# A change to a kernel

A Trainium2 kernel in Tile. Each change is traced through the code before it is run; then its result is given, and at the end why.

## The kernel

This version passes the check below. Parts that the changes do not touch are left out, as marked.

~~~python
from contextlib import ExitStack
import concourse.bass as bass
import concourse.tile as tile
from concourse import mybir
from concourse.masks import make_identity
from concourse._compat import with_exitstack
F32 = mybir.dt.float32
BF = mybir.dt.bfloat16
I32 = mybir.dt.int32
AF = mybir.ActivationFunctionType
ALU = mybir.AluOpType
AX = mybir.AxisListType
PSUM = bass.MemoryType.PSUM
# ... lines 14 to 34 left out
):
    nc = tc.nc
    P = 128
    N, D = x.shape
    E, A = edge_attr.shape
    L, R = weights.shape[:2]
    NT = (N + P - 1) // P
    NP = NT * P
    K = R * NP
# ... lines 44 to 46 left out
    S = P - 1
# ... lines 48 to 52 left out
    DC = D // P
    NB = (R + 1) * DC
    const = ctx.enter_context(tc.tile_pool(name="const", bufs=1))
# ... lines 56 to 58 left out
    sums = dram.tile([K, D], F32, name="sums")
# ... lines 60 to 67 left out
    ident = const.tile([P, P], F32, name="ident")
# ... lines 69 to 72 left out
    nc.gpsimd.iota(iota_f, pattern=[[1, P]], base=0, channel_multiplier=0,
                   allow_small_or_imprecise_dtypes=True)
    rel = const.tile([P, P], F32, name="rel")
    nc.gpsimd.iota(rel, pattern=[[1, P]], base=0, channel_multiplier=-1,
                   allow_small_or_imprecise_dtypes=True)
    row_f = const.tile([P, 1], F32, name="row_f")
    nc.gpsimd.iota(row_f, pattern=[[1, 1]], base=0, channel_multiplier=1,
                   allow_small_or_imprecise_dtypes=True)
    before = const.tile([P, P], F32, name="before")
    nc.vector.tensor_scalar(before, rel, 0.0, None, op0=ALU.is_gt)
    after = const.tile([P, P], F32, name="after")
    nc.vector.tensor_scalar(after, rel, 0.0, None, op0=ALU.is_lt)
# ... lines 85 to 90 left out
    ew_sb = const.tile([A1, D], F32, name="ew_sb")
# ... lines 92 to 103 left out
    GA = 8
    with tc.tile_pool(name="keys", bufs=1) as keys, tc.tile_pool(name="hot", bufs=3) as hot, \
            tc.tile_pool(name="hist", bufs=1, space=PSUM) as hist_p:
# ... lines 107 to 142 left out
        nc.gpsimd.iota(iota_b, pattern=[[1, iota_b.shape[1]]], base=0, channel_multiplier=0,
                       allow_small_or_imprecise_dtypes=True)
# ... lines 145 to 176 left out
        nc.tensor.matmul(first_p, before, count, start=True, stop=False)
# ... lines 178 to 181 left out
        nc.tensor.matmul(used_p, ident, first, start=True, stop=False, skip_group_check=True)
# ... lines 183 to 185 left out
        with tc.tile_pool(name="rank", bufs=3) as rank, \
                tc.tile_pool(name="rank_p", bufs=2, space=PSUM) as rank_p:
# ... lines 188 to 204 left out
                    same = rank.tile([EP, 4, P], BF, name="same")
# ... lines 206 to 235 left out
    with tc.tile_pool(name="prep1", bufs=1) as prep1, tc.tile_pool(name="prep", bufs=3) as prep, \
            tc.tile_pool(name="prep_p", bufs=2, space=PSUM) as prep_p:
# ... lines 238 to 270 left out
        done = prep1.tile([P, 1], F32, name="done")
        nc.vector.tensor_scalar(done, row_f, 0.0, None, op0=ALU.is_gt)
        for c0 in range(0, T, 200):
            c1 = min(T, c0 + 200)
            to_p = prep_p.tile([P, 200, 2], F32, name="to_p")
            for t0 in range(c0, c1, 4):
                h = min(4, c1 - t0)
                oh = prep.tile([P, 4, P], F32, name="oh_seg")
# ... lines 279 to 292 left out
    edge = ctx.enter_context(tc.tile_pool(name="edge", bufs=3))
    wpool = ctx.enter_context(tc.tile_pool(name="wpool", bufs=1))
    node = ctx.enter_context(tc.tile_pool(name="node", bufs=1))
    eps = const.tile([P, 1], F32, name="eps")
    nc.vector.memset(eps, EPS)
    def edge_phase(l, x_rows, readers):
        with tc.tile_pool(name=f"edge_p{l}", bufs=3, space=PSUM) as edge_p:
            last, puts = None, []
            for t0 in range(0, T, 2):
                if t0 % GA == 0:
                    g = min(GA, T - t0)
                    at = edge.tile([A1, GA, P], F32, name="at", bufs=2)
# ... lines 305 to 314 left out
                oh = edge.tile([P, 2, P], F32, name="oh")
# ... lines 316 to 345 left out
    def node_phase(l, w_sb, x_in, x_out, puts):
        loads = []
        rows = sums.rearrange("(r c p) d -> c p r d", r=R, p=P)
        with tc.tile_pool(name=f"node_p{l}", bufs=2, space=PSUM) as node_p:
            for c in range(NT):
                n = P if c < NT - 1 else NLAST
                h = node.tile([P, R, D], F32, name="h", bufs=2)
                loads.append(nc.sync.dma_start(h, rows[c]))
                after_all(loads[-1], puts)
                hs = node.tile([P, R, D], F32, name="hs")
                nc.vector.tensor_mul(hs, h, inv[:, c::NT, None].to_broadcast([P, R, D]))
                t_p = node_p.tile([P, NB, P], F32, name="t_p")
                for k in range(NB):
                    r, d = divmod(k, DC)
                    block = hs[:, r, d * P:(d + 1) * P] if r < R else x_in[:, c, d * P:(d + 1) * P]
                    nc.tensor.transpose(t_p[:, k, :], block, ident)
                t_s = node.tile([P, NB, P], F32, name="t_s")
                nc.scalar.activation(t_s[:, :NB // 2], t_p[:, :NB // 2], AF.Copy)
# ... lines 364 to 368 left out
                nc.vector.scalar_tensor_tensor(x_sb[:, c, :], o_p, 0.0, x_in[:, c, :],
                                               op0=ALU.max, op1=ALU.add)
# ... lines 371 to 373 left out
                y = node.tile([P, D], F32, name="y")
                nc.vector.tensor_add(y, x_sb[:, c, :], x0[:, c, :])
                stats = node.tile([P, nc.vector.BN_STATS_DIM], F32, name="stats")
                nc.vector.bn_stats(stats, y)
                mv = node.tile([P, nc.vector.BN_AGGR_DIM], F32, name="mv")
                nc.vector.bn_aggr(mv, stats)
                std = node.tile([P, 1], F32, name="std")
                nc.scalar.activation(std, mv[:, 1:2], AF.Sqrt, bias=eps)
                rstd = node.tile([P, 1], F32, name="rstd")
                nc.vector.reciprocal(rstd, std)
                o_s = node.tile([P, D], F32, name="o_s", bufs=2)
# ... lines 385 to 393 left out
def ordered_path(ctx, tc, x, attr_laid, A, weights, roots, biases, edge_w, edge_b, out, src, src_i, seg, place_i, consts, x_root,
                 first_rows, nodes, meta, flag, keep, filled, ready_ats):
    nc = tc.nc
    P = 128
    N, D = x.shape
    E = src.shape[0]
    L, R = weights.shape[:2]
# ... lines 401 to 403 left out
    U = T // 2
    assert OCT * A == P
    DC = D // P
    WK = R * WIN
    AHEAD = 10
    Z, last = zone_of(N, E), last_pairs(N, E)
    ZU = first_zone(N, E)
    lots = lots_of(N)
    classes = R * NT
    node_i, next_i = nodes
    order, _, _, least, most = schedule(N, E, 1, 0)
    reach = []
    for u, (lo, hi) in enumerate(zip(least, most)):
        if u < order[0]:
            reach.append((ASIDE + lo, ASIDE + hi))
        elif lo // RING == hi // RING:
            reach.append((lo % RING, hi % RING))
        else:
            reach.append((0, RING - 1))
    ident, ones, iota_w = consts
    dram = ctx.enter_context(tc.tile_pool(name="dram_o", bufs=1, space=DRAM))
    x_mid = [dram.tile([N + P, D], F32, name=f"x_mid{l}") for l in range(L - 1)]
    ew_all = [dram.tile([P, 4 * D], F32, name=f"ew_all{q}") for q in range(-(-U // 2))]
    oh_all = [dram.tile([P, 4 * WK], BF, name=f"oh_all{q}") for q in range(-(-U // 2))]
    table = dram.tile([(classes + 2 * Z) * P, D + 2], F32, name="zone_table")
    big = ctx.enter_context(tc.tile_pool(name="big", bufs=1))
    only = ExitStack()
    early_pool = only.enter_context(tc.tile_pool(name="first", bufs=1, side="right"))
    ew_sb, bias, seed = staged(x_root)
    blank = early_pool.tile([P, D + 2], F32, name="blank")
    x_all = big.tile([P, NT, D], F32, name="x_all")
    acc = big.tile([P, DC + 1, R, ASIDE + 2 * P + WIN], F32, name="acc")
    inv = big.tile([P, NT, R], F32, name="inv")
    zero, eps, full_ones = filled
    def zero_acc(n0, n1):
        nc.scalar.activation(acc[:, :, :, n0:n1], zero[:, :, None, None].to_broadcast([P, DC + 1, R, n1 - n0]), AF.Copy)
    zero_acc(P, 3 * P)
    zero_at = {0: (3 * P, 4 * P), 2: (ASIDE, ASIDE + P), 4: (ASIDE + P, ASIDE + 2 * P + WIN), 6: (4 * P, 5 * P),
               8: (5 * P, 6 * P), 10: (6 * P, 7 * P), 12: (7 * P, 8 * P), 14: (0, P), 16: (RING, ASIDE)}
    nc.vector.memset(x_all[:, NT - 1, :], 0.0)
    def zero_rows():
        for rows_of in x_mid:
            nc.sync.dma_start(rows_of[N - P:N, :], x_all[:, NT - 1, :])
    src_r = big.tile(list(src_i.shape), I32, name="src_r")
    src_e = big.tile([P, 2 * EARLY], I32, name="src_e")
    came = big.tile([P, 2 * EARLY, P], F32, name="came")
    came_i = came.bitcast(I32)
    edge = ctx.enter_context(tc.tile_pool(name="edge", bufs=2))
    all_rows = big.tile([P, ROWS, 2, 2, D + 1], F32, name="xs")
    nc.gpsimd.memset(all_rows.rearrange("p n k i d -> p (n k i) d")[:, :, D:], 1.0)
    rooms = [all_rows[:, n] for n in range(ROWS)]
    wpool = ctx.enter_context(tc.tile_pool(name="wpool", bufs=1))
    o_pool = ctx.enter_context(tc.tile_pool(name="o_p", bufs=1, space=PSUM))
    r_pool = ctx.enter_context(tc.tile_pool(name="r_p", bufs=1, space=PSUM))
# ... lines 458 to 464 left out
    def load_root(l):
        r_sb = wpool.tile([P, DC, D], F32, name="r_sb")
# ... lines 467 to 470 left out
    def load_at(g):
        if g in ready_ats:
            return ready_ats.pop(g)
        at = early_pool.tile([P, GROUP // 2, P], F32, name="at", bufs=2)
        nc.sync.dma_start(at.rearrange("p q e -> p (q e)"), attr_laid[g])
        return at
    def load_one_at(q):
        at = early_pool.tile([P, P], F32, name="at_q", bufs=2)
        j = q % (GROUP // 2)
        nc.sync.dma_start(at, attr_laid[2 * q // GROUP][:, j * P:(j + 1) * P])
        return at
    zt = 2 * Z
# ... lines 483 to 489 left out
    before = early_pool.tile([P, P], BF, name="before")
# ... lines 491 to 494 left out
    while len(sort_at) <= -(-zt // 3):
# ... lines 496 to 498 left out
    def sort_begin():
        mine = src_i[:, :zt]
        nc.gpsimd.iota(iota_c, pattern=[[1, classes]], base=0, channel_multiplier=0, allow_small_or_imprecise_dtypes=True)
        nc.vector.tensor_scalar(slot_i, mine, 7, None, op0=ALU.arith_shift_right)
        nc.vector.tensor_copy(class_f, slot_i)
        for r in range(1, R):
            nc.vector.tensor_scalar(rank, seg[:, :zt], r * WIN - 0.5, float(NT), op0=ALU.is_gt, op1=ALU.mult)
# ... lines 506 to 510 left out
        nc.gpsimd.iota(aside, pattern=[[P, 3 * SETTLE]], base=classes * P, channel_multiplier=1,
                       allow_small_or_imprecise_dtypes=True)
# ... lines 513 to 575 left out
        to, of, here, back = ((src_r, src_i, N - P, N), (src_e, mine, N - 2 * P, N - P))[k // 4]
# ... lines 577 to 600 left out
    def open_late():
        nonlocal late_pool, ident_b
        only.close()
        late_pool = ctx.enter_context(tc.tile_pool(name="late", bufs=1, side="right", reuse_waits="tile"))
        ident_b = late_pool.tile([P, P], BF, name="ident_b")
        nc.vector.tensor_copy(ident_b, ident)
    def layer(l, r_sb, b_sb, ats, early, ready, pools):
        h_pool = pools.enter_context(tc.tile_pool(name="h_p", bufs=2, space=PSUM))
        ew_pool = pools.enter_context(tc.tile_pool(name="ew_p", bufs=OCT // 2, space=PSUM))
# ... lines 610 to 621 left out
        CH = DC + 1 if l == 0 else DC
        xs, ew_ps, ohs, h_ps, h_ss, o_ps, rs = {}, {}, {}, {}, {}, {}, {}
        x0s, mvs, oh_bs, t_ss, places = {}, {}, {}, {}, []
        r_next, ats_next, early_next = (None, None), {}, {}
        at_qs, wide = {}, {}
        seen, h_bank, hot, waiting, summed = [0], {}, {}, [], {}
        (ew_ss, oh_ls, zone), ready_next = ready, ({}, {}, {})
# ... lines 629 to 651 left out
        def behind(got, u, i):
            tc.add_manual_dep(got.ins, summed[u, i].ins.name, mybir.DependencyInfo(
# ... lines 654 to 656 left out
        def scatter():
            if waiting:
                there, q, k, i = waiting.pop(0)
# ... lines 660 to 664 left out
                tc.declare_no_dep(put.ins, group="zone", reason="each edge has a row of its own")
                tc.add_to_no_dep_group("zone", put.ins)
        def pairs_of(q):
            return range((tiles_of(q) + 1) // 2)
        def tiles_of(q):
            return lots[q - ZU // 2][2] if 2 * q >= ZU else 2 * min(2, U - 2 * q)
        def rows_of(u, i):
            return xs[u // 2][:, u % 2, i, :]
        def load_ew(q, into=None):
            if q in ew_ss:
                return
            if 2 * q >= ZU:
                there = zone[q] = late_pool.tile([P, 2, 2, D + 2], F32, name="zone", bufs=2)
                xs[q] = there[:, :, :, :D]
                r, b, n = lots[q - ZU // 2]
                t = r * NT + b
                nc.sync.dma_start(there.rearrange("p k i w -> p (k i) w")[:, :n],
# ... lines 682 to 687 left out
        def load_oh(q, into=None):
# ... lines 689 to 692 left out
            into[q] = late_pool.tile([P, 4, WK], BF, name="oh_l", bufs=3)
            nc.sync.dma_start(into[q][:, :n].rearrange("p t w -> p (t w)"), oh_all[q][:, :n * WK])
        def keep_ew(q):
            n = len(pairs_of(q))
            if 2 * q < Z:
                there = early_pool.tile([P, 2, 2, D + 2], F32, name="keep", bufs=KEEP)
                nc.scalar.activation(there[:, :, :, :D], ew_ps[q], AF.Copy)
                nc.vector.tensor_copy(there[:, :, :, D:], meta[:, 4 * q:4 * q + 4, :].rearrange("p (k i) w -> p k i w", k=2))
                waiting.extend((there, q, k, i) for k in range(2) for i in range(2))
                return
            ew_s = early_pool.tile([P, 2, 2, D + 2], F32, name="keep", bufs=KEEP).rearrange("p k i w -> p (k i w)")
            ew_s = ew_s[:, :4 * D].rearrange("p (k i d) -> p k i d", k=2, i=2)
            nc.scalar.activation(ew_s[:, :n], ew_ps[q][:, :n], AF.Copy)
            nc.sync.dma_start(ew_all[q][:, :n * 2 * D], ew_s[:, :n].rearrange("p k i d -> p (k i d)"))
        def seed_ew(q):
            n = len(pairs_of(q))
            ew_ps[q] = ew_pool.tile([P, 2, 2, D], F32, name="ew_p")
            if 2 * q >= ZU:
                row_in = zone[q].bitcast(BF).rearrange("p k i w -> p (k i) w")
                for i in range(tiles_of(q)):
                    nc.tensor.matmul(ew_ps[q][:, 0].rearrange("p i d -> p (i d)")[:, i * P:(i + 1) * P],
                                     row_in[:, i, 2 * D + 3:2 * D + 4].to_broadcast([P, P]), ident_b,
                                     start=(i == 0), stop=(i == tiles_of(q) - 1), skip_group_check=True)
                return
            if l > 0:
                nc.scalar.activation(ew_ps[q][:, :n], ew_ss[q][:, :n], AF.Copy)
                return
            if len(ew_ps) > OCT // 2:
                nc.scalar.activation(ew_ps[q][:, :n], seed[:, None, None, :].to_broadcast([P, n, 2, D]), AF.Copy)
        def choose(q):
            n = tiles_of(q)
            hot[q] = late_pool.tile([P, 4, P], F32, name="hot", bufs=2)
            nc.vector.tensor_scalar(hot[q][:, :n].rearrange("p i e -> p (i e)"),
                                    ew_ps[q][:, 0].rearrange("p i d -> p (i d)")[:, :n * P],
                                    node_i[:, 0:1], None, op0=ALU.is_equal)
        def expand(q):
            _, b, n = lots[q - ZU // 2]
            for i in range(n):
                nc.tensor.matmul(ew_ps[q][:, i // 2, i % 2, :], hot[q][:, i, :], x_all[:, b + i, :],
                                 start=(i % 2 == 0), stop=(i % 2 == 1 or i == n - 1), skip_group_check=True)
        def make_ew(q):
            n = len(pairs_of(q))
            at = at_qs[q] if 2 * q < order[0] else ats[2 * q // GROUP][:, q % (GROUP // 2), :]
            done = seen[0]
            seen[0] += n
            for k in range(max(0, min(n, OCT - done))):
                nc.tensor.matmul(ew_ps[q][:, k].rearrange("p i d -> p (i d)"), full_ones[:PARTS, :],
                                 bias.rearrange("p i d -> p (i d)"), start=True, stop=False)
            for k in range(n):
                half = slice(k * 2 * A, (k + 1) * 2 * A)
                nc.tensor.matmul(ew_ps[q][:, k].rearrange("p i d -> p (i d)"), at[half, :],
                                 ew_sb[half].rearrange("p i d -> p (i d)"), start=False, stop=True,
                                 skip_group_check=done + k >= OCT)
        def gather_early(p):
            u = order[p]
            if first_of(p, 2):
                early_next[u // 2] = room(rooms)[:, :, :, :D]
            gather_pair(nc, early_next[u // 2], x_mid[l][:N, :], src_e, u, order[0], hold=hold_early)
        def complete(q):
            for k in pairs_of(q):
                rest = (r_pool if k else o_pool).tile([P, 2, D], F32, name="r_p" if k else "o_p")
                for i in range(2):
                    nc.tensor.matmul(rest[:, i, :], came[:, 4 * q + 2 * k + i - 2 * order[0], :], x_all[:, 1, :],
                                     start=True, stop=True)
                nc.vector.tensor_add(xs[q][:, k], rest, xs[q][:, k])
        def weigh(q, pairs=None):
            pairs = pairs_of(q) if pairs is None else pairs
            n = 1 if tiles_of(q) == 1 else 2
            there = xs[q][:, pairs.start:pairs.stop, :n]
            nc.vector.tensor_mul(there, ew_ps[q][:, pairs.start:pairs.stop, :n], there)
            nc.scalar.activation(there, there, AF.Relu)
        def weigh_last(q, k):
            for i in range(2):
                there = xs[q][:, k, i, :]
                nc.vector.tensor_mul(there, ew_ps[q][:, k, i, :], there)
                nc.scalar.activation(there, there, AF.Relu)
        def one_hot(q):
            ohs[q] = edge.tile([P, 4, WK], F32, name="oh", bufs=3)
            n = tiles_of(q)
            if q in oh_ls:
                nc.scalar.activation(ohs[q][:, :n], oh_ls[q][:, :n], AF.Copy)
                return
            for i in reversed(range(n)):
                at = zone[q][:, i // 2, i % 2, D:D + 1] if q in zone else seg[:, 4 * q + i:4 * q + i + 1]
                nc.vector.tensor_scalar(ohs[q][:, i, :], iota_w[:, :, :WIN], at, None, op0=ALU.is_equal)
            if l == 0:
                oh_bs[q] = early_pool.tile([P, 4, WK], BF, name="oh_b", bufs=3)
                nc.scalar.activation(oh_bs[q][:, :n], ohs[q][:, :n], AF.Copy)
                if 2 * q >= Z:
                    nc.sync.dma_start(oh_all[q][:, :n * WK], oh_bs[q][:, :n].rearrange("p t w -> p (t w)"))
        def reduce(u):
            span = span_of[u]
            bank, part = banks[span]
            first = opens(u) and part == 0
            if first:
                h_bank[bank] = h_pool.tile([P, 4 * P], F32, name="h_p")
            if opens(u):
                h_ps[span] = h_bank[bank][:, part * D:] if share > 1 else h_bank[bank]
            h_p = h_ps[span]
            n = min(2, tiles_of(u // 2))
            if turned(span, last):
                for i in range(n):
                    t = u % 2 * 2 + i
                    if l == 0 and u // 2 in wide:
                        summed[u, i] = nc.tensor.matmul(h_p[:WK, :D + 1], ohs[u // 2][:, t, :], wide[u // 2][:, u % 2, i, :],
                                         start=(i == 0 and first), stop=(i == n - 1 and closes(u)), skip_group_check=True)
                        continue
                    summed[u, i] = nc.tensor.matmul(h_p[:WK, :D], ohs[u // 2][:, t, :], rows_of(u, i),
                                     start=(i == 0 and first), stop=(i == n - 1 and closes(u)), skip_group_check=True)
                    if l == 0:
                        summed[u, i] = nc.tensor.matmul(h_p[:WK, D:D + 1], oh_bs[u // 2][:, t, :], full_ones[:, 0:1],
                                         start=False, stop=(i == n - 1 and closes(u)), skip_group_check=True)
                return
            for i in range(n):
                for d in range(CH):
                    summed[u, i] = nc.tensor.matmul(h_p[:, d * WK:(d + 1) * WK],
                                     rows_of(u, i)[:, d * P:(d + 1) * P] if d < DC else full_ones,
                                     (ohs if d < DC else oh_bs)[u // 2][:, u % 2 * 2 + i, :],
                                     start=(i == 0 and d == 0 and first), stop=(i == n - 1 and closes(u)), skip_group_check=True)
        def take(span):
            n = D + 1 if l == 0 else D
            h_ss[span] = edge.tile([P, D + 1], F32, name="h_s", bufs=4)
            nc.scalar.activation(h_ss[span][:WK, :n], h_ps[span][:WK, :n], AF.Copy)
        def turn(span):
            for d in range(DC):
                nc.tensor.transpose(h_ps[span][:, d * WK:(d + 1) * WK], h_ss[span][:WK, d * P:(d + 1) * P], ident[:WK, :WK])
            if l == 0:
                nc.tensor.matmul(h_ps[span][:, DC * WK:(DC + 1) * WK], h_ss[span][:WK, D:D + 1].to_broadcast([WK, P]),
                                 ident[:WK, :WK], start=True, stop=True)
        def add(span):
            u = span[0]
            if u >= ZU:
                r = lots[u // 2 - ZU // 2][0]
                there = acc[:, :DC, r, ASIDE:ASIDE + WK]
                nc.vector.tensor_tensor(there, h_ps[span][:, :DC * WK].rearrange("p (c w) -> p c w", c=DC), there, op=ALU.add)
                return
            if u < Z:
                _, alone = nc.values_load_multi_w_load_instructions(
                    place_i[0:1, u:u + 1], engines=[mybir.EngineType.DVE], min_val=0,
                    max_val=ASIDE + 2 * P - 1, skip_runtime_bounds_check_because="it is a place in acc")
                at_place = alone[0]
            else:
                if places[:1] != [u // 8]:
                    u0 = u // 8 * 8
                    _, loaded = nc.values_load_multi_w_load_instructions(
                        place_i[0:1, u0:min(u0 + 8, U)], engines=[mybir.EngineType.DVE], min_val=0,
                        max_val=ASIDE + 2 * P - 1, skip_runtime_bounds_check_because="it is a place in acc")
                    places[:] = [u // 8, *loaded]
                at_place = places[1 + u % 8]
            place = nc.s_assert_within(at_place, *reach[u],
                                       skip_runtime_bounds_check_because="it is a place in acc")
            there = acc[:, :CH, :, bass.ds(place, WIN)]
            nc.vector.tensor_tensor(there, h_ps[span][:, :CH * WK].rearrange("p (c r w) -> p c r w", c=CH, r=R), there, op=ALU.add)
        def root_turn(c):
            rs[c] = r_pool.tile([P, 2, DC * P], F32, name="r_p")
            for d in range(DC):
                nc.tensor.transpose(rs[c][:, 0, d * P:(d + 1) * P], x_all[:, c, d * P:(d + 1) * P], ident)
        def root_turned(c):
            t_ss[c] = edge.tile([P, DC, P], F32, name="t_s", bufs=1)
            nc.scalar.activation(t_ss[c], rs[c][:, 0, :], AF.Copy)
        def root_mul(c):
            for d in range(DC):
                nc.tensor.matmul(rs[c][:, 1, :], t_ss[c][:, d, :], r_sb[:, d, :], start=(d == 0), stop=(d == DC - 1))
# ... lines 856 to 859 left out
        def node_mul(c, part):
# ... lines 861 to 864 left out
            for j, r in enumerate(parts_of(c)[part]):
                for d in range(DC):
                    nc.tensor.matmul(o_p[:n, j, :], acc[:, d, r, slot:slot + n], w_sb[:, r * DC + d, :],
                                     start=(d == 0), stop=(d == DC - 1))
            if l == 0 and part == 0:
                for r in range(R):
                    nc.tensor.transpose(o_p[:n, 1, r:r + 1], acc[0:1, DC, r, slot:slot + n], ident[0:1, 0:1])
        def slot_of(c):
            return c % (RING // P) * P if c > 1 else ASIDE + c * P
        def move():
            there = acc[:, :CH, :, ASIDE + P:ASIDE + 2 * P]
            nc.vector.tensor_add(there, there, acc[:, :CH, :, P:2 * P])
        def wrap():
            nc.vector.tensor_add(acc[:, :CH, :, :WIN], acc[:, :CH, :, :WIN], acc[:, :CH, :, RING:ASIDE])
        def clear(slot):
            nc.scalar.activation(acc[:, :CH, :, slot:slot + P],
                                 zero[:, :, None, None].to_broadcast([P, CH, R, P]), AF.Copy)
            if slot == 0:
                nc.scalar.activation(acc[:, :CH, :, RING:ASIDE], zero[:, :, None, None].to_broadcast([P, CH, R, WIN]),
                                     AF.Copy)
        def node_end(c, part):
# ... lines 886 to 891 left out
            for j, r in enumerate(parts_of(c)[part]):
                nc.vector.scalar_tensor_tensor(root, o_p[:n, j, :], inv[:n, c, r:r + 1], root, op0=ALU.mult, op1=ALU.add)
            if part < len(parts_of(c)) - 1:
                return
            nc.vector.scalar_tensor_tensor(x_all[:n, c, :], root, 0.0, x_all[:n, c, :], op0=ALU.max, op1=ALU.add)
# ... lines 897 to 900 left out
            stats = edge.tile([P, nc.vector.BN_STATS_DIM], F32, name="stats")
# ... lines 902 to 951 left out
        for it in range(-11, max(starts) + 8):
# ... lines 953 to 1018 left out
            for span in add_at.get(it, ()):
                add(span)
# ... lines 1021 to 1035 left out
            if pair(WEIGH + 2) is not None and first_of(it + WEIGH + 2, 2) and pair(WEIGH + 2) >= ZU:
# ... lines 1037 to 1057 left out
        assert not waiting
# ... lines 1059 to 1064 left out
WIN = 40
GAP = 8
RING = 1024
ASIDE = RING + WIN
ROOTS = 21
GROUP = 8
ROWS = 8
OCT = 4
PARTS = 3
FIRST = 6
# ... lines 1075 to 1081 left out
KEEP = 3
CLEARS = 21
CLEAR_EVERY = 5
FIND_AT = 240
FIND_EVERY = 2
SORT_AT = 4
SORT_EVERY = 6
ZONE_AT = 114
ZONE_SPACE = 7.1
MIDDLE_AT = 12
LOT_AT = 8
LOT_SPACE = 4.5
LOT_MORE = 0.04
QUICK = 5
STAGED = 4
LOT = 4
FILLED = 32
SETTLE = 4
WEIGH = 2
ASTRAY = 1024
def zone_of(N, E):
    P = 128
    U = -(-E // (2 * P))
    node = lambda e: N * min(1.0, e / E) ** 2
    v = 2
    while v < U and node(2 * P * (v + 2)) * (1 + 6 / (2 * P * (v + 2)) ** 0.5) + 2 <= 3 * WIN:
        v += 2
    return v
def last_pairs(N, E):
    P = 128
    return -(-int(E * (P / N) ** 0.5 + ASTRAY / 2) // (4 * P)) * 2
def first_pairs(N, E):
    P = 128
    return int((E * (2 * P / N) ** 0.5 - ASTRAY / 2) / (4 * P)) * 2
def first_zone(N, E):
    return -(-E // (2 * 128 * GROUP)) * GROUP
def lots_of(N):
    blocks = -(-N // 128)
    return [(r, b, min(LOT, blocks - b)) for b in range(0, blocks, LOT) for r in range(3)]
def zone_pairs(N, E):
    ZU = first_zone(N, E)
    return [(ZU + 2 * j, ZU + 2 * j + (n + 1) // 2) for j, (_, _, n) in enumerate(lots_of(N))]
def places_of(N, E):
    K = first_pairs(N, E)
    quads = [K + ZONE_AT + int(ZONE_SPACE * j) for j in range(zone_of(N, E) // 2)]
    lots = [K + LOT_AT + int(LOT_SPACE * j + LOT_MORE * j * j) for j in range(len(lots_of(N)))]
    return [w + w % 2 for w in quads], [w + w % 2 for w in lots], K + MIDDLE_AT
def spans_of(N, E):
    P = 128
    U = -(-E // (2 * P))
    K = first_pairs(N, E)
    Z = zone_of(N, E)
    last = last_pairs(N, E)
    quads, lots, middle = places_of(N, E)
    stops = {K, last, last + 5, middle, *quads, *lots}
    node = lambda e: N * min(1.0, e / E) ** 2
    spans, u = [(v, v + 2) for v in range(0, Z, 2)], Z
    while u < U:
        v = u + 1
        while v < U and v not in stops:
            wide = node(2 * P * (v + 1)) - node(2 * P * u)
            if wide + 2 + 3 * wide / (2 * P * (v + 1 - u)) ** 0.5 > WIN:
# ... lines 1144 to 1151 left out
def turned(span, last):
    return span[0] != last and span[1] > span[0] + 1
def order_of(N, E, l):
    U = -(-E // 256)
    K = first_pairs(N, E)
    Z = zone_of(N, E)
    last = last_pairs(N, E)
    opening = [u for u, _ in spans_of(N, E) if u % 2 == 0 and u >= K]
    order = list(range(K, U)) + list(range(K - 1, last - 1, -1))
    where = lambda w: order.index(min(u for u in opening if u >= w))
    quads, lots, middle = places_of(N, E)
    if l == 0:
        for w, u in zip(quads, range(0, Z, 2)):
            at = where(w)
            order[at:at] = (u, u + 1)
    else:
        for w, (u, v) in zip(lots, zone_pairs(N, E)):
            at = where(w)
            order[at:at] = range(u, v)
    at = where(middle)
    order[at:at] = range(last - 1, Z - 1, -1)
    return order
def stages(N, E, share, l):
    order = order_of(N, E, l)
    last = last_pairs(N, E)
    at = {u: p for p, u in enumerate(order)}
    spans = sorted(spans_in(N, E, l), key=lambda s: min(at[s[0]], at[s[1] - 1]))
    opens = [min(at[u], at[v - 1]) for u, v in spans]
    closes = [max(at[u], at[v - 1]) for u, v in spans]
# ... lines 1181 to 1188 left out
    for k, group in enumerate(groups):
        done = closes[group[-1]]
# ... lines 1191 to 1208 left out
def schedule(N, E, share, l):
    P = 128
    U = -(-E // (2 * P))
    NT = -(-N // P)
    K = first_pairs(N, E)
# ... lines 1214 to 1217 left out
    done = []
    for c in range(NT):
        edges = E * min(1.0, (P * (c + 1) / N) ** 0.5)
        u = U if c == NT - 1 else min(U, -(-int(edges) // (2 * P)) + 4)
        done.append(max(added[s] for s in spans if K <= s[0] < U and (s[0] < u or s[0] == K)))
    node = lambda e: int(N * min(1.0, max(0.0, e / E)) ** 2)
    least = [node(2 * P * u - ASTRAY) for u in range(U)]
    most = [node(2 * P * u + ASTRAY) for u in range(U)]
    for u in range(last, U):
        least[u] = max(least[u], P)
    moved = done[1] + 1
# ... lines 1229 to 1231 left out
    for c in range(2, NT):
        if starts[0] is None and ready <= max(done[c] + 2, step + 4):
            step = starts[0] = max(ready, step + 4)
        apart = 2 if c > NT - QUICK and step == starts[c - 1] else 4
        step = starts[c] = max(done[c] + paces(c, NT), step + apart)
# ... lines 1237 to 1239 left out
    for s in spans:
        u, p = s[0], added[s]
        if u >= U:
            assert p <= starts[0]
        elif u >= K:
            assert all(p <= starts[c] or least[u] >= P * (c + 1) for c in range(2, NT))
            assert p <= moved or least[u] >= 2 * P
            assert all(p < starts[c] or least[u] >= P * c for c in range(8, NT, 8))
            for b in range(RING // P + 1, (most[u] + WIN - 1) // P + 1):
                assert (moved + 2 if b - RING // P == 1 else starts[b - RING // P] + 4) < p
        else:
            assert most[u] <= 2 * P and p <= starts[1] and (p <= starts[0] or u >= last)
# ... lines 1252 to 1256 left out
    D = x_root.shape[2]
# ... lines 1258 to 1272 left out
def kernel_body(ctx, tc, x, src, dst, edge_attr, edge_type, weights, roots, biases, edge_w,
                            edge_b, attr_laid, src_laid, dst_laid, type_laid, out):
    nc = tc.nc
    P = 128
    N, D = x.shape
    E = src.shape[0]
    NT = (N + P - 1) // P
    TC = src_laid.shape[1]
    T = (E + P - 1) // P
    T -= T % -2
    U = T // 2
    WK = 3 * WIN
    K = schedule(N, E, 1, 0)[0][0]
    keep = ctx.enter_context(tc.tile_pool(name="keep", bufs=1))
    ident = keep.tile([P, P], F32, name="ident_o")
    make_identity(nc, ident)
    ones = keep.tile([1, P], F32, name="ones_o")
    nc.vector.memset(ones, 1.0)
    filled = []
    for name, width, value, kind in (("zero_o", 1, 0.0, F32), ("eps", 1, EPS, F32), ("full_ones", P, 1.0, BF)):
        filled.append(keep.tile([P, width], kind, name=name))
        nc.vector.memset(filled[-1], value)
    iota_w = keep.tile([P, WK // WIN, WIN + GAP], F32, name="iota_w")
    nc.gpsimd.iota(iota_w, pattern=[[WIN, WK // WIN], [1, WIN + GAP]], base=0, channel_multiplier=0,
                   allow_small_or_imprecise_dtypes=True)
    node_i = keep.tile([P, 1], F32, name="node_i")
    nc.gpsimd.iota(node_i, pattern=[[0, 1]], base=0, channel_multiplier=1, allow_small_or_imprecise_dtypes=True)
    src_i = keep.tile([P, TC], I32, name="src_io")
    seg = keep.tile([P, TC], F32, name="seg_o")
    src_f = keep.tile([P, 2 * FIRST], I32, name="src_f")
    place_i = keep.tile([1, U], I32, name="place_i")
    flag = keep.tile([1, 1], I32, name="flag")
    meta = keep.tile([P, 2 * zone_of(N, E), 2], F32, name="meta")
    next_i = keep.tile([P, 1], F32, name="next_i")
    nc.vector.tensor_scalar(next_i, node_i, float(P), None, op0=ALU.add)
    x_root = keep.tile([P, ROOTS, D], F32, name="x_root")
    with tc.tile_pool(name="look", bufs=1) as look, tc.tile_pool(name="look_p", bufs=2, space=PSUM) as look_p, \
            tc.manual_schedule():
        nc.sync.dma_start(src_f, src_laid[:, 2 * K:2 * (K + FIRST)])
# ... lines 1312 to 1317 left out
        for j in range(2):
            there = x_root[:, 2 * FIRST + 2 * j:2 * FIRST + 2 * j + 2, :].rearrange("p i (h e) -> p (i h) e", e=P)
            nc.sync.dma_start(there.rearrange("p q e -> p (q e)"), attr_laid[K // GROUP + j])
            ready_ats[K // GROUP + j] = there
        ew_sb, bias, seed = staged(x_root)
        A = edge_w.shape[0]
        nc.scalar.dma_start(seed, edge_b[None, :].to_broadcast([P, D]))
        nc.vector.memset(ew_sb, 0.0)
        for j in range(OCT):
            nc.scalar.dma_start(ew_sb[j * A:(j + 1) * A, j % 2, :], edge_w)
        limits = look.tile([1, 2, U], F32, name="limits")
        nc.gpsimd.iota(limits, pattern=[[2 * ASTRAY, 2], [2 * P, U]], base=-ASTRAY, channel_multiplier=0,
# ... lines 1330 to 1337 left out
        for u in schedule(N, E, 1, 0)[0][:FIRST]:
# ... lines 1339 to 1341 left out
            gather_pair(nc, first_rows[u // 2], x, src_f, u, K)
        dst_t = look.tile([P, TC], F32, name="dst_t")
        nc.vector.tensor_copy(dst_t, dst_raw)
        base = look.tile([1, U], F32, name="base")
        nc.vector.tensor_scalar(base, dst_t[0:1, 0:2 * U:2], float(N - 1), 0.0, op0=ALU.min, op1=ALU.max)
        base_g = look.tile([1, U], F32, name="base_g")
        nc.vector.tensor_copy(base_g, base)
        Z, last = zone_of(N, E), last_pairs(N, E)
        nc.vector.tensor_copy(base_g[:, 1:Z:2], base[:, 0:Z:2])
# ... lines 1351 to 1353 left out
        runs = []
        for u, v in spans_of(N, E)[Z // 2:]:
# ... lines 1356 to 1359 left out
        for u, n, k in runs:
            if n > 1:
                there = base_g[:, u:u + n * k].rearrange("p (k n) -> p k n", n=n)
                first = base[:, u:u + n * k].rearrange("p (k n) -> p k n", n=n)[:, :, 0:1]
                nc.vector.tensor_copy(there[:, :, 1:], first.to_broadcast([1, k, n - 1]))
        base_p = look_p.tile([P, 512], F32, name="base_p", bufs=1)
        nc.tensor.matmul(base_p[:, :U], ones, base_g, start=True, stop=True)
        nc.vector.tensor_sub(limits[:, 0, :], limits[:, 0, :], base)
        nc.vector.scalar_tensor_tensor(limits[:, 1, :], base, 0.01, limits[:, 1, :], op0=ALU.add, op1=ALU.subtract)
# ... lines 1369 to 1374 left out
        tiles, rest = divmod(E, P)
        nc.vector.tensor_reduce(ends[:, 0:1], off[:, :tiles], AX.X, ALU.max)
        nc.vector.tensor_reduce(ends[:, 2:3], off[:, :tiles], AX.X, ALU.min)
        if rest:
            nc.vector.tensor_copy(ends[:rest, 3:4], off[:rest, tiles:tiles + 1])
            nc.vector.tensor_copy(ends[:rest, 1:2], ends[:rest, 3:4])
            nc.vector.tensor_tensor(ends[:rest, 2:3], ends[:rest, 2:3], ends[:rest, 3:4], op=ALU.min)
        beyond = look.tile([P, 1], F32, name="beyond")
        nc.vector.tensor_tensor(beyond, ends[:, 0:1], ends[:, 1:2], op=ALU.max)
        nc.vector.tensor_scalar(beyond, beyond, float(1 - WIN), None, op0=ALU.add)
        nc.vector.scalar_tensor_tensor(beyond, ends[:, 2:3], -1.0, beyond, op0=ALU.mult, op1=ALU.max)
        tail = look.tile([P, 1], F32, name="tail")
        for u, v, nodes in ((0, Z, WK), (Z, K, 2 * P)):
            nc.vector.tensor_reduce(tail, dst_t[:, 2 * u:2 * v], AX.X, ALU.max)
            nc.vector.scalar_tensor_tensor(beyond, tail, float(1 - nodes), beyond, op0=ALU.add, op1=ALU.max)
        beyond_p = look_p.tile([1, P], F32, name="beyond_p", bufs=1)
        nc.tensor.transpose(beyond_p, beyond, ident)
        worst = look.tile([1, 1], F32, name="worst")
        nc.vector.tensor_reduce(worst, beyond_p, AX.X, ALU.max)
        nc.vector.tensor_tensor(worst, worst, astray, op=ALU.max)
        nc.vector.tensor_scalar(flag, worst, 0.0, None, op0=ALU.is_gt)
        left = look.tile([P, D], F32, name="left")
        is_row = look.tile([P, PARTS], F32, name="is_row")
        part = look.tile([P, D], BF, name="part")
        rows_of = look.tile([P, D], F32, name="rows_of")
        for k in range(PARTS):
            rest_of = left if k else seed
            nc.vector.tensor_scalar(is_row[:, k:k + 1], node_i, float(k), None, op0=ALU.is_equal)
# ... lines 1403 to 1405 left out
            if k:
                nc.vector.scalar_tensor_tensor(rows_of, part, is_row[:, k:k + 1], rows_of, op0=ALU.mult, op1=ALU.add)
            else:
                nc.vector.tensor_scalar(rows_of, part, is_row[:, k:k + 1], None, op0=ALU.mult)
        nc.vector.tensor_copy(bias, rows_of[:PARTS, None, :].to_broadcast([PARTS, 2, D]))
        nc.vector.tensor_copy(meta[:, :, 0], dst_t[:, :2 * Z])
# ... lines 1412 to 1418 left out
        nc.vector.tensor_scalar(ring[:, :K], base_g[:, :K], float(ASIDE), None, op0=ALU.add)
        nc.vector.tensor_copy(place_i, ring[:, :U])
        nc.vector.scalar_tensor_tensor(seg[:, :2 * U], typ_t[:, :2 * U], float(WIN), off[:, :2 * U],
                                       op0=ALU.mult, op1=ALU.add)
    unordered = nc.values_load(flag[0:1, 0:1], min_val=0, max_val=1)
    with tc.If(unordered == 0):
        ordered_path(tc, x, attr_laid, edge_attr.shape[1], weights, roots, biases, edge_w, edge_b, out, src, src_i, seg, place_i,
                     (ident, ones, iota_w), x_root, first_rows, (node_i, next_i), meta, flag, keep, filled, ready_ats)
# ... lines 1427 to 1431 left out
def laid_out(inputs):
    import numpy as _np
    P = 128
    attr = _np.asarray(inputs["edge_attr_32"])
    E, A = attr.shape
    U = -(-E // (2 * P))
    G = -(-U // GROUP)
    rows = _np.zeros((G * GROUP * 2 * P, A), attr.dtype)
    rows[:E] = attr
    laid = rows.reshape(G, GROUP // 2, 2, 2, P, A).transpose(0, 2, 3, 5, 1, 4)
    out = {"attr_laid": _np.ascontiguousarray(laid).reshape(G, OCT * A, GROUP // 2 * P)}
# ... lines 1443 to 1470 left out
~~~

## The check

Each version is built for the chip and then run in the instruction-level simulator with its race detector on. The run must end, and the outputs must be finite and agree with the reference within bounds. A version can fail by a data race, a semaphore race, a deadlock, NaN or inf, wrong values, a read of memory that it has not written, or a refusal by the build. The simulator fills memory that was never written with NaN and refuses most reads of bytes that still belong to an earlier tile. Tile gives a tile its slot at its first write; tiles of one tag take their slots in the order in which the code first writes them, while other ready work may be reordered; a deadlock over slots is found when the kernel is built.

## Change 1, to the kernel above

~~~diff
--- before.py
+++ after.py
@@ -738,11 +738,11 @@
             for k in range(max(0, min(n, OCT - done))):
                 nc.tensor.matmul(ew_ps[q][:, k].rearrange("p i d -> p (i d)"), full_ones[:PARTS, :],
                                  bias.rearrange("p i d -> p (i d)"), start=True, stop=False)
-            for k in range(n):
-                half = slice(k * 2 * A, (k + 1) * 2 * A)
-                nc.tensor.matmul(ew_ps[q][:, k].rearrange("p i d -> p (i d)"), at[half, :],
-                                 ew_sb[half].rearrange("p i d -> p (i d)"), start=False, stop=True,
-                                 skip_group_check=done + k >= OCT)
+            for i in range(2):
+                for k in range(n):
+                    rows = slice((2 * k + i) * A, (2 * k + i + 1) * A)
+                    nc.tensor.matmul(ew_ps[q][:, k, i, :], at[rows, :], ew_sb[rows, i, :], start=False, stop=(i == 1),
+                                     skip_group_check=done + k >= OCT)
         def gather_early(p):
             u = order[p]
             if first_of(p, 2):
~~~

### Trace

1. The single hunk, in `make_ew`, replaces one matmul per pair `k` by two, with `i` outside and `k` inside. The output narrows from `ew_ps[q][:, k]` (2·D columns) to `ew_ps[q][:, k, i, :]` (D columns). The operand rows go from `half` (2A partitions) to `rows` (A partitions) of `at` and `ew_sb`. `stop` becomes `(i == 1)`. It touches PSUM tag `ew_p`; no pool, semaphore or allocation changes.

2. Sizes. `assert OCT * A == P` with `OCT = 4` gives A = 32. D is not printed. `rs[c][:, 1, :]` has DC·P columns and `h_p` is `[P, 4 * P]` holding `CH * WK` columns with WK = 120, so CH ≤ 4 and DC ≤ 3. The old output of 2·D fp32 columns must fit one 512-column bank, so D ≤ 256. `expand` sets `start=(i % 2 == 0)`, one group per pair `k`, and `ew_pool` has `bufs=OCT // 2` while `make_ew` primes `OCT` = 4 pair slots. That fits D = 256: `ew_p` is 4 KiB, bank 0 for k = 0 and bank 1 for k = 1. With D = 128 both pairs would lie in one bank. Either way, `[:, k, 0, :]` and `[:, k, 1, :]` share a bank.

3. The loop by hand, n = 2:
- i=0, k=0: rows 0:32, pair 0, columns 0:D.
- i=0, k=1: rows 64:96, pair 1, columns 0:D.
- i=1, k=0: rows 32:64, pair 0, columns D:2D.
- i=1, k=1: rows 96:128, pair 1, columns D:2D.

With n = 1, possible on the last q when U is odd: rows 0:32 then rows 32:64, back to back, in one bank.

4. Are the values the same? `nc.vector.memset(ew_sb, 0.0)` is followed by `dma_start(ew_sb[j * A:(j + 1) * A, j % 2, :], edge_w)`. For j = 2k+i, j % 2 = i, so `ew_sb[rows, i, :]` is exactly `edge_w`. The old matmul added the other 32 rows times zeros, and the new one drops those terms. In `laid_out`, `transpose(0, 2, 3, 5, 1, 4)` orders partitions as (k, i, A), which matches `(2 * k + i) * A`. The arithmetic is unchanged, and every byte read was written by the DMAs above.

5. Are the operands legal? Both start at the same partition, one of 0, 32, 64, 96. The Trainium skill's "TensorE: Matmul & The Clock Gate" states that the row tile position follows the operands' start partition at 0/32/64/96, and lists four K=32 row tiles as a measured packing. The output starts at partition 0 and is D ≤ 256 columns wide. No refusal follows from the shapes.

6. Written-bits. No new matmul has `start=True`. The first four pair slots get the bias matmul with `start=True` over all 2·D columns, which sets the bits on both halves. Later tiles are seeded by `nc.scalar.activation(ew_ps[q][:, :n], seed..., AF.Copy)`, and the bits stay set. The new writes together cover the same columns, so each adds once onto the bias.

7. Group flags while `done + k < OCT`, where the group check is active. The i=0 matmul continues the open group with `stop=False`. The i=1 matmul closes it with `stop=True` on columns D:2D only. Per bank this gives start, middle, stop in order. Whether the group check tracks a group by bank or by exact columns is not printed; a refusal there is a lesser possibility.

8. Can two row tiles write one bank together? Before, with D = 256, rows 0:64 wrote bank 0 and rows 64:128 wrote bank 1, one row tile per bank. Now bank 0 is written from rows 0:32 and from rows 32:64, and bank 1 from rows 64:96 and 96:128, each on all 128 output partitions. The Trainium skill's "PSUM — Partial Sum Buffer" states that different row tiles cannot access one bank at the same time, that software must synchronise them, and that such a pair of one tiling mode in one bank × quadrant raises the collision error.

9. Does anything keep them apart? The columns 0:D and D:2D are disjoint, so no data dependency joins the two writes. Tile gives two TensorE instructions in one bank queue order only. Matmuls start and end in program order, but those on distinct row groups run concurrently, starting about 4 ns apart. The one matmul between the pair, rows 64:96, is itself on a third row group and holds nothing back. All four use distinct row groups and can be in the array at once. The hunk adds no wait and no manual dependency.

10. Neighbours. The bias matmul uses `full_ones[:PARTS, :]`, row group 0, and writes the columns the later matmuls accumulate onto; overlap in both bytes and, formerly, row group held it against its successor. Now the i=1 writes come from other row groups, which is a further exposure of the same kind. The readers `weigh` and `keep_ew` depend on all writers of the tile through Tile, so those reads stay ordered.

11. Weighing. Values, coverage and operand shapes hold. The same-bank writes from different row tiles occur on every `make_ew` call, from the first one in layer 0, on every schedule. A refusal by the group check rests on behaviour that is not printed. The forecast is a PSUM bank conflict between the TensorE writes from rows 0:32 and rows 32:64, reported as a data race.

Verdict before the run: it fails with a data race (chance of passing: 17 in 100).

### Result

The version failed with a data race.

~~~text
PsumBankConflict: PSUM bank conflict (core 0): PE WRITE(ew_p_696) and the earlier PE WRITE(ew_p_696) both use PSUM bank 5, partitions 0-31, and nothing orders them: the earlier instruction is PE instruction #6 and engine PE is only synchronized with PE instructions through #2. PSUM collision: two Tensor Engine matmuls from different row tiles (stationary operands at SBUF partitions 0 and 64, tiling mode 32x128) write the same PSUM bank quadrant (partitions 0-127 and 0-127) without ordering. The PE array runs different row tiles of one tiling mode concurrently; on trn2 this is NRT error 1004 (PSUM_COLLISION) at 4 or more fp32 columns per matmul and silently wrong sums at 1-2 columns.
Prior Instruction I-705 :  PE Matmult out=[dt.float32@ew_p_696_set+512:[[1024, 128], [1, 512]]] in=[dt.bfloat16@x_root_83_set+9728:[[10752, 3], [1, 512]], dt.bfloat16@full_ones_69_set:[[128, 3], [1, 128]]] start_tensor_calc=True stop_tensor_calc=False tile_size=(32, 128) tile_position=(0, 0) ldweights=False  update:S[PE_49]+=2
Current Instruction I-707 :  PE Matmult wait:S[DMAHW7_49]>=16 out=[dt.float32@ew_p_696_set+512:[[1024, 128], [1, 256]]] in=[dt.float32@x_root_83_set+348416:[[5376, 32], [1, 256]], dt.float32@x_root_83_set+347392:[[5376, 32], [1, 128]]] start_tensor_calc=False stop_tensor_calc=False tile_size=(32, 128) tile_position=(64, 0)  update:S[PE_49]++1
~~~

## Why change 1 failed

Another version passed the same check. Against the failing version (the hunks that bear on the fault; 9 others are left out):

~~~diff
--- before.py
+++ after.py
@@ -738,11 +738,11 @@
             for k in range(max(0, min(n, OCT - done))):
                 nc.tensor.matmul(ew_ps[q][:, k].rearrange("p i d -> p (i d)"), full_ones[:PARTS, :],
                                  bias.rearrange("p i d -> p (i d)"), start=True, stop=False)
-            for i in range(2):
-                for k in range(n):
-                    rows = slice((2 * k + i) * A, (2 * k + i + 1) * A)
-                    nc.tensor.matmul(ew_ps[q][:, k, i, :], at[rows, :], ew_sb[rows, i, :], start=False, stop=(i == 1),
-                                     skip_group_check=done + k >= OCT)
+            for k in range(n):
+                half = slice(k * 2 * A, (k + 1) * 2 * A)
+                nc.tensor.matmul(ew_ps[q][:, k].rearrange("p i d -> p (i d)"), at[half, :],
+                                 ew_sb[half].rearrange("p i d -> p (i d)"), start=False, stop=True,
+                                 skip_group_check=done + k >= OCT)
         def gather_early(p):
             u = order[p]
             if first_of(p, 2):
~~~

The reported pair is the bias matmul for `k = 1` and the new `i = 0, k = 1` matmul. I-705 uses `full_ones[:PARTS, :]`: 3 rows, tile (32, 128) at row 0, 512 columns from offset 512 of `ew_p`, bank 5. I-707 uses rows `(2*1+0)*32` = 64:96, tile (32, 128) at row 64, and writes 256 columns from the same offset. It waits only on `DMAHW7_49`, not on `PE_49`.

The rule is in the message and in the Trainium skill's "PSUM — Partial Sum Buffer", which agree: different row tiles of one tiling mode must not write one bank × quadrant unsynchronised.

The bias lines also stand in the passing kernel, followed by `at[half, :]` on rows 64:128 into the same bank. That operand has 2A = 64 rows, so likely a tiling mode other than 32x128; no message prints it. Cutting `half` to 32-row `rows` put both writers in one mode.

The passing version restores `half` and adds no wait in the printed hunk. That removes the same-mode pair, but whether the mixed-mode pair is safe on a chip is not run, and the skill's measurement covers one mode only. By the message, the failing version would also fail on a chip: error 1004 at 4 or more fp32 columns, here 256.

The trace in hindsight. Right rule, wrong pair: step 11 named "rows 0:32 and rows 32:64"; the first conflict is the bias matmul (row 0) against rows 64:96. Steps 8 and 9 decided it.
Step 8, "one row tile per bank": the second bank also took the bias write from row 0, so two.
Step 10, "formerly, row group held it": for `k = 1` the bias sat at row 0 and its successor at rows 64:128. It lists only "the i=1 writes"; `i = 0, k = 1` is exposed first. Overlap in bytes held nothing either: I-707 writes 256 of the columns that I-705 writes, and still has no wait on `PE_49`.
The trace's own pair was not reached, and is absent from the passing version.
Settled: D = 256, inferred in step 2.

To carry over. When a matmul's contraction is cut to fewer partitions, list every TensorE writer of that PSUM bank, unchanged bias or seeding matmuls included, with tile size and row position. Two with the same tile size and different rows that write one quadrant of it need a wait or an explicit drain between them, or separate banks.
